# A change to a kernel

A Trainium2 kernel in Tile for eight cores. Each change is traced through the code before it is run; then its result is given, and at the end why.

## The inputs

From the reference program:

~~~python
kernel_name = 'mk_macaron_d1_jaxref_r8_60652c'
_drawn_inputs = setup_float32
def setup_float32(seed: int=0):
    np.random.seed(seed)
    _w = jnp.asarray
    def _L0_attn_setup():
        import jax, jax.numpy as jnp
        import numpy as np
        B, S, D = (4, 256, 128)
        key = jax.random.key(0)
        k1, k2, k3, k4 = jax.random.split(key, 4)
        x = jax.random.normal(k1, (B, S, D), dtype=jnp.float32)
        Qw = jax.random.normal(k2, (D, D), dtype=jnp.float32) / 40
        Kw = jax.random.normal(k3, (D, D), dtype=jnp.float32) / 40
        Vw = jax.random.normal(k4, (D, D), dtype=jnp.float32) / 40
        return {'x': x, 'Qw': Qw, 'Kw': Kw, 'Vw': Vw}
    _L0_attn_in = _L0_attn_setup()
    def _L0_ffn_setup():
        import jax, jax.numpy as jnp
        import numpy as np
        B, S, D, H, E = (2, 256, 128, 512, 8)
        key = jax.random.key(0)
        k0, k1, k2, k3 = jax.random.split(key, 4)
        x = jax.random.normal(k0, (B, S, D), dtype=jnp.float32)
        router_w = jax.random.normal(k1, (E, D), dtype=jnp.float32) * 0.02
        w1 = jax.random.normal(k2, (E, D, H), dtype=jnp.float32) * 0.02
        w2 = jax.random.normal(k3, (E, H, D), dtype=jnp.float32) * 0.02
        return {'x': x, 'router_w': router_w, 'w1': w1, 'w2': w2}
    _L0_ffn_in = _L0_ffn_setup()
    _d = {'L0_attn_x': _L0_attn_in['x'], 'L0_attn_Qw': _L0_attn_in['Qw'], 'L0_attn_Kw': _L0_attn_in['Kw'], 'L0_attn_Vw': _L0_attn_in['Vw'], 'L0_ffn_router_w': _L0_ffn_in['router_w'], 'L0_ffn_w1': _L0_ffn_in['w1'], 'L0_ffn_w2': _L0_ffn_in['w2']}
    _x0 = _d['L0_attn_x']
    _d['L0_attn_x'] = jax.random.normal(jax.random.fold_in(jax.random.key(0), 1), (4, 512, 128), dtype=_x0.dtype)
    del _x0
    return _d
def setup_float32(seed=0):
    import zlib
    import numpy as np
    out = dict(_drawn_inputs(seed))
    spreads = {}
    factors = {'L0_attn_Qw': 8.0, 'L0_attn_Kw': 8.0}
    for name, (base, spread) in spreads.items():
        noise = np.random.default_rng([zlib.crc32(name.encode()), seed]).standard_normal(out[name].shape)
        drawn = base * np.exp(spread * noise) if base else spread * noise
        out[name] = jnp.asarray(drawn.astype(out[name].dtype))
    for name, factor in factors.items():
        out[name] = (out[name] * factor).astype(out[name].dtype)
    return out
def setup_inputs():
    return {k: jnp.asarray(v).astype(jnp.bfloat16) for k, v in setup_float32(0).items()}
~~~

## The kernel

This version passes the check below.

~~~python
import numpy as np
import concourse.bass as bass
import concourse.tile as tile
from concourse import mybir
BF = mybir.dt.bfloat16
F32 = mybir.dt.float32
U32 = mybir.dt.uint32
ALU = mybir.AluOpType
ACTF = mybir.ActivationFunctionType
AX = mybir.AxisListType
NEG = -1.0e30
E_ = 8
def input_shard_spec():
    return {"L0_attn_x": (("core_a", "core_b"), "hbm", None)}
def kernel(tc, ins, outs):
    nc = tc.nc
    out = outs[0]
    x, qw, kw, vw = (ins[k] for k in ("L0_attn_x", "L0_attn_Qw", "L0_attn_Kw", "L0_attn_Vw"))
    rw, w1, w2 = (ins[k] for k in ("L0_ffn_router_w", "L0_ffn_w1", "L0_ffn_w2"))
    import contextlib
    with contextlib.ExitStack() as st:
        const = st.enter_context(tc.tile_pool(name="const", bufs=1))
        work = st.enter_context(tc.tile_pool(name="work", bufs=2))
        hpool = st.enter_context(tc.tile_pool(name="hpool", bufs=3))
        ph = st.enter_context(tc.tile_pool(name="ph", bufs=2, space=bass.MemoryType.PSUM))
        py = st.enter_context(tc.tile_pool(name="py", bufs=2, space=bass.MemoryType.PSUM))
        pt = st.enter_context(tc.tile_pool(name="pt", bufs=2, space=bass.MemoryType.PSUM))
        xt = const.tile([128, 2, 128], BF, name="xt")
        nc.sync.dma_start(out=xt[:], in_=x[:, :, :].rearrange("b (p j) d -> p (b j) d", j=2))
        rwt = const.tile([8, 128], BF, name="rwt")
        nc.scalar.dma_start(out=rwt[:], in_=rw[:, :])
        w1t, w2t = [], []
        for e in range(E_):
            a = const.tile([128, 512], BF, name=f"w1_{e}")
            b = const.tile([128, 4, 128], BF, name=f"w2_{e}")
            (nc.sync if e % 2 == 0 else nc.scalar).dma_start(out=a[:], in_=w1[e, :, :])
            (nc.scalar if e % 2 == 0 else nc.sync).dma_start(
                out=b[:], in_=w2[e, :, :].rearrange("(p c) d -> p c d", c=4))
            w1t.append(a)
            w2t.append(b)
        qkv = const.tile([128, 3, 128], BF, name="qkv")
        for i, w in enumerate((qw, kw, vw)):
            nc.sync.dma_start(out=qkv[:, i, :], in_=w[:, :])
        pmd = nc.inline_tensor(np.array([[0.0 if r % 2 else NEG] * 128 for r in range(8)], np.float32), name="pmtab")
        pid = nc.sync.partition_id()
        pm32 = const.tile([128, 1], F32, name="pm32")
        nc.sync.dma_start(out=pm32[:], in_=pmd[bass.ds(pid, 1), :].rearrange("a p -> p a"))
        ident = const.tile([128, 128], BF, name="ident")
        nc.gpsimd.memset(ident[:], 0.0)
        nc.gpsimd.affine_select(out=ident[:], in_=ident[:], compare_op=ALU.not_equal, fill=1.0, base=0,
                                pattern=[[-1, 128]], channel_multiplier=1)
        mk = const.tile([128, 2, 2, 128], BF, name="mk")
        mkT = const.tile([128, 2, 2, 128], BF, name="mkT")
        nc.gpsimd.memset(mk[:], 0.0)
        nc.gpsimd.memset(mkT[:], 0.0)
        for a in range(2):
            for b in range(2):
                nc.gpsimd.affine_select(out=mk[:, a, b, :], in_=mk[:, a, b, :], compare_op=ALU.is_ge, fill=NEG,
                                        base=a - b, pattern=[[-2, 128]], channel_multiplier=2)
                nc.gpsimd.affine_select(out=mkT[:, a, b, :], in_=mkT[:, a, b, :], compare_op=ALU.is_ge, fill=NEG,
                                        base=b - a, pattern=[[2, 128]], channel_multiplier=-2)
        ones = const.tile([128, 128], BF, name="ones")
        nc.gpsimd.memset(ones[:], 1.0)
        ebase = const.tile([128, 16], F32, name="ebase")
        nc.gpsimd.memset(ebase[:], float(np.e))
        mhalf = const.tile([128, 2], F32, name="mhalf")
        nc.gpsimd.memset(mhalf[:], -0.5)
        iot = const.tile([128, 8], F32, name="iot")
        nc.gpsimd.iota(out=iot[:], pattern=[[1, 8]], base=0, channel_multiplier=0, allow_small_or_imprecise_dtypes=True)
        pm = const.tile([128, 256], BF, name="pm")
        nc.vector.tensor_copy(out=pm[:], in_=pm32[:].to_broadcast([128, 256]))
        rps = pt.tile([128, 8], BF, name="rps", tag="pt")
        nc.tensor.transpose(rps[:], rwt[:], ident[:8, :8])
        rwT = const.tile([128, 8], BF, name="rwT")
        nc.vector.tensor_copy(out=rwT[:], in_=rps[:])
        qps = pt.tile([128, 2, 128], BF, name="qps", tag="pt")
        for i in range(2):
            nc.tensor.transpose(qps[:, i, :], qkv[:, i, :], ident[:])
        qkT = const.tile([128, 2, 128], BF, name="qkT")
        nc.vector.tensor_copy(out=qkT[:], in_=qps[:])
        mps = pt.tile([128, 128], F32, name="mps", tag="pt")
        nc.tensor.matmul(mps[:], lhsT=qkT[:, 0, :], rhs=qkT[:, 1, :], start=True, stop=True)
        Mt = const.tile([128, 128], BF, name="Mt")
        nc.vector.tensor_scalar(out=Mt[:], in0=mps[:], scalar1=float(128 ** -0.5), scalar2=None, op0=ALU.mult)
        def ln_T(src, name):
            mv = work.tile([128, 2, 2], F32, name="mv")
            xn = work.tile([128, 2, 128], BF, name="xn")
            rstd = work.tile([128, 2], F32, name="rstd")
            for j in range(2):
                bs = work.tile([128, 6], F32, name="bs")
                nc.vector.bn_stats(out=bs[:], in_=src[:, j, :])
                nc.vector.bn_aggr(out=mv[:, j, :], in_=bs[:])
            nc.vector.tensor_scalar(out=rstd[:], in0=mv[:, :, 1], scalar1=1e-5, scalar2=None, op0=ALU.add)
            nc.gpsimd.tensor_tensor(out=rstd[:], in0=rstd[:], in1=mhalf[:], op=ALU.pow)
            tp = pt.tile([128, 2, 128], BF, name="tp", tag="pt")
            for j in range(2):
                nc.vector.tensor_scalar(out=xn[:, j, :], in0=src[:, j, :], scalar1=mv[:, j, 0:1],
                                        scalar2=rstd[:, j:j + 1], op0=ALU.subtract, op1=ALU.mult)
                nc.tensor.transpose(tp[:, j, :], xn[:, j, :], ident[:])
            xT = const.tile([128, 256], BF, name=name)
            nc.vector.tensor_copy(out=xT[:], in_=tp[:].rearrange("p j t -> p (j t)"))
            return xT
        def router(xT):
            lp = pt.tile([128, 2, 8], F32, name="lp", tag="pt")
            for j in range(2):
                nc.tensor.matmul(lp[:, j, :], lhsT=xT[:, j * 128:(j + 1) * 128], rhs=rwT[:], start=True, stop=True)
            mx = work.tile([128, 2, 8], F32, name="mx")
            ix = work.tile([128, 2, 8], U32, name="ix")
            lg = work.tile([128, 2, 8], F32, name="lg")
            nc.vector.tensor_copy(out=lg[:], in_=lp[:])
            for j in range(2):
                nc.vector.max(out=mx[:, j, :], in_=lg[:, j, :])
                nc.vector.max_index(out=ix[:, j, :], in_max=mx[:, j, :], in_values=lg[:, j, :])
            ps = work.tile([128, 2, 8], F32, name="ps")
            nc.vector.tensor_tensor(out=ps[:], in0=mx[:], in1=mx[:, :, 0:1].to_broadcast([128, 2, 8]), op=ALU.subtract)
            nc.gpsimd.tensor_tensor(out=ps[:].rearrange("p a b -> p (a b)"), in0=ebase[:],
                                    in1=ps[:].rearrange("p a b -> p (a b)"), op=ALU.pow)
            z = work.tile([128, 2], F32, name="z")
            s = work.tile([128, 2], F32, name="s")
            nc.vector.tensor_reduce(out=z[:], in_=ps[:], axis=AX.X, op=ALU.add)
            nc.vector.tensor_reduce(out=s[:], in_=ps[:, :, 0:2], axis=AX.X, op=ALU.add)
            nc.vector.scalar_tensor_tensor(out=s[:], in0=z[:], scalar=1e-9, in1=s[:], op0=ALU.mult, op1=ALU.add)
            nc.vector.reciprocal(out=s[:], in_=s[:])
            ck = work.tile([128, 2, 2], F32, name="ck")
            nc.vector.scalar_tensor_tensor(out=ck[:], in0=ps[:, :, 0:2], scalar=0.5,
                                           in1=s[:].unsqueeze(2).to_broadcast([128, 2, 2]), op0=ALU.mult, op1=ALU.mult)
            oh = work.tile([128, 2, 2, 8], F32, name="oh")
            cw = work.tile([128, 2, 8], F32, name="cw")
            for j in range(2):
                for k in range(2):
                    nc.vector.tensor_copy(out=z[:, 0:1], in_=ix[:, j, k:k + 1])
                    nc.vector.tensor_scalar(out=oh[:, j, k, :], in0=iot[:], scalar1=z[:, 0:1],
                                            scalar2=ck[:, j, k:k + 1], op0=ALU.is_equal, op1=ALU.mult)
            nc.vector.tensor_tensor(out=cw[:], in0=oh[:, :, 0, :], in1=oh[:, :, 1, :], op=ALU.add)
            return cw
        def ffn(src, xT, cw, res, last):
            acc = src
            for e in range(E_):
                h = ph.tile([128, 4, 256], F32, name="h", tag="ph")
                for c in range(4):
                    nc.tensor.matmul(h[:, c, :], lhsT=w1t[e][:].rearrange("d (m c) -> d c m", c=4)[:, c, :],
                                     rhs=xT[:], start=True, stop=True)
                hT = hpool.tile([128, 4, 256], BF, name="hT")
                nc.scalar.activation(out=hT[:], in_=h[:], func=ACTF.Gelu)
                y = py.tile([128, 2, 128], F32, name="y", tag="py")
                nacc = res if e == E_ - 1 else work.tile([128, 2, 128], F32, name="acc")
                for j in range(2):
                    for c in range(4):
                        nc.tensor.matmul(y[:, j, :], lhsT=hT[:, c, j * 128:(j + 1) * 128], rhs=w2t[e][:, c, :],
                                         start=(c == 0), stop=(c == 3))
                for j in range(2):
                    nc.vector.scalar_tensor_tensor(out=nacc[:, j, :], in0=y[:, j, :], scalar=cw[:, j, e:e + 1],
                                                   in1=acc[:, j, :], op0=ALU.mult, op1=ALU.add)
                acc = nacc
        xT1 = ln_T(xt, "xT1")
        cw1 = router(xT1)
        x1 = const.tile([128, 2, 128], F32, name="x1")
        ffn(xt, xT1, cw1, x1, False)
        kT = ln_T(x1, "kT")
        every = const.tile([128, 8, 256], BF, name="every")
        with tc.collective(replica_groups=[list(range(8))], shared_outs=[every[:]], sems=1) as cc:
            (recv,) = cc.sems
            inc = cc.remote_dma_broadcast_einops(every[:], kT[:], remote_sem=recv, repeat="R p f -> S p R f")
            cc.wait_inc(recv, inc, acquire=[every[:]])
        kP = const.tile([128, 256], BF, name="kP")
        vpid = nc.vector.partition_id()
        peer = nc.vector.snap((vpid // 2) * 2 + (1 - vpid % 2))
        nc.vector.tensor_copy(out=kP[:], in_=every[:, bass.ds(peer, 1), :])
        qp = pt.tile([128, 256], F32, name="qp", tag="pt")
        nc.tensor.matmul(qp[:], lhsT=Mt[:], rhs=kT[:], start=True, stop=True)
        qT = const.tile([128, 256], BF, name="qT")
        nc.vector.tensor_copy(out=qT[:], in_=qp[:])
        keys = [kT, kP]
        S = ph.tile([128, 2, 512], F32, name="S", tag="ph")
        for j in range(2):
            q = qT[:, j * 128:(j + 1) * 128]
            nc.tensor.matmul(S[:, j, 0:256], lhsT=q, rhs=kT[:], start=True, stop=False)
            nc.tensor.matmul(S[:, j, 0:256], lhsT=ident[:], rhs=mk[:, j, :, :].rearrange("p a b -> p (a b)"),
                             start=False, stop=True)
            nc.tensor.matmul(S[:, j, 256:512], lhsT=q, rhs=kP[:], start=True, stop=False)
            nc.tensor.matmul(S[:, j, 256:512], lhsT=ident[:], rhs=pm[:], start=False, stop=True)
        nm = work.tile([128, 2], F32, name="nm")
        nc.vector.tensor_reduce(out=nm[:], in_=S[:], axis=AX.X, op=ALU.max, negate=True)
        dg = const.tile([128, 2, 128], BF, name="dg")
        for j in range(2):
            nc.vector.tensor_scalar(out=dg[:, j, :], in0=ident[:], scalar1=nm[:, j:j + 1], scalar2=None, op0=ALU.mult)
        ST = ph.tile([128, 4, 256], F32, name="ST", tag="ph")
        for kb in range(4):
            kk = keys[kb // 2][:, (kb % 2) * 128:(kb % 2 + 1) * 128]
            nc.tensor.matmul(ST[:, kb, :], lhsT=kk, rhs=qT[:], start=True, stop=False)
            nc.tensor.matmul(ST[:, kb, :], lhsT=ones[:], rhs=dg[:].rearrange("p a b -> p (a b)"), start=False, stop=False)
            rm = mkT[:, kb, :, :].rearrange("p a b -> p (a b)") if kb < 2 else pm[:]
            nc.tensor.matmul(ST[:, kb, :], lhsT=ident[:], rhs=rm, start=False, stop=True)
        V = const.tile([128, 4, 129], BF, name="V")
        nc.gpsimd.memset(V[:, :, 128:129], 1.0)
        vp = py.tile([128, 4, 128], F32, name="vp", tag="py")
        for kb in range(4):
            kk = keys[kb // 2][:, (kb % 2) * 128:(kb % 2 + 1) * 128]
            nc.tensor.matmul(vp[:, kb, :], lhsT=kk, rhs=qkv[:, 2, :], start=True, stop=True)
        nc.vector.tensor_copy(out=V[:, :, 0:128], in_=vp[:])
        PT = const.tile([128, 4, 256], BF, name="PT")
        nc.scalar.activation(out=PT[:], in_=ST[:], func=ACTF.Exp)
        x2 = const.tile([128, 2, 128], F32, name="x2")
        for j in range(2):
            o = pt.tile([128, 129], F32, name="o", tag="pt")
            for kb in range(4):
                nc.tensor.matmul(o[:], lhsT=PT[:, kb, j * 128:(j + 1) * 128], rhs=V[:, kb, :],
                                 start=(kb == 0), stop=(kb == 3))
            rl = work.tile([128, 1], F32, name="rl")
            nc.vector.reciprocal(out=rl[:], in_=o[:, 128:129])
            nc.vector.scalar_tensor_tensor(out=x2[:, j, :], in0=o[:, 0:128], scalar=rl[:], in1=x1[:, j, :],
                                           op0=ALU.mult, op1=ALU.add)
        xT3 = ln_T(x2, "xT3")
        cw3 = router(xT3)
        fin = const.tile([128, 256], BF, name="fin")
        ffn(x2, xT3, cw3, fin[:].rearrange("p (j d) -> p j d", j=2), True)
        allo = const.tile([128, 8, 256], BF, name="allo")
        with tc.collective(replica_groups=[list(range(8))], shared_outs=[allo[:]], sems=1) as cc:
            (recv,) = cc.sems
            inc = cc.remote_dma_broadcast_einops(allo[:], fin[:], remote_sem=recv, repeat="R p f -> S p R f")
            cc.wait_inc(recv, inc, acquire=[allo[:]])
        of = out[:, :, :].flatten().rearrange("(r p f) -> p r f", r=8, p=128)
        nc.sync.dma_start(out=of, in_=allo[:])
~~~

## The check

Each version is built for the chip and then run in the instruction-level simulator with its race detector on. The run must end, and the outputs must be finite and agree with the reference within bounds. A version can fail by a data race, a semaphore race, a deadlock, NaN or inf, wrong values, a read of memory that it has not written, or a refusal by the build. The simulator fills memory that was never written with NaN and refuses most reads of bytes that still belong to an earlier tile. Tile gives a tile its slot at its first write; tiles of one tag take their slots in the order in which the code first writes them, while other ready work may be reordered; a deadlock over slots is found when the kernel is built.

## Change 1, to the kernel above

~~~diff
--- before.py
+++ after.py
@@ -1,223 +1,334 @@
-import numpy as np
+import contextlib
 import concourse.bass as bass
 import concourse.tile as tile
 from concourse import mybir
+from concourse.libnrt import PhysicalAddress, get_dma_mask_from_physical, logical_to_physical_core_id
 BF = mybir.dt.bfloat16
 F32 = mybir.dt.float32
 U32 = mybir.dt.uint32
 ALU = mybir.AluOpType
 ACTF = mybir.ActivationFunctionType
 AX = mybir.AxisListType
+ET = mybir.EngineType
 NEG = -1.0e30
 E_ = 8
+STEP = 0.54
 def input_shard_spec():
-    return {"L0_attn_x": (("core_a", "core_b"), "hbm", None)}
+    return {"L0_attn_x": (("core_a", "core_b"), None, None)}
+def route(arm, rank):
+    log = arm.logical - arm.logical % 8 + rank
+    phys = logical_to_physical_core_id(log, arm.node_id_4)
+    dst = PhysicalAddress.from_phys(phys, node_id=arm.node_id_4)
+    return dict(pid=dst.pnc, routing_id=dst.rid,
+                dma_engine_mask=get_dma_mask_from_physical(int(arm) % 128, phys))
 def kernel(tc, ins, outs):
     nc = tc.nc
     out = outs[0]
     x, qw, kw, vw = (ins[k] for k in ("L0_attn_x", "L0_attn_Qw", "L0_attn_Kw", "L0_attn_Vw"))
     rw, w1, w2 = (ins[k] for k in ("L0_ffn_router_w", "L0_ffn_w1", "L0_ffn_w2"))
-    import contextlib
     with contextlib.ExitStack() as st:
         const = st.enter_context(tc.tile_pool(name="const", bufs=1))
         work = st.enter_context(tc.tile_pool(name="work", bufs=2))
-        hpool = st.enter_context(tc.tile_pool(name="hpool", bufs=3))
-        ph = st.enter_context(tc.tile_pool(name="ph", bufs=2, space=bass.MemoryType.PSUM))
+        hpool = st.enter_context(tc.tile_pool(name="hpool", bufs=4))
+        ph = st.enter_context(tc.tile_pool(name="ph", bufs=3, space=bass.MemoryType.PSUM))
         py = st.enter_context(tc.tile_pool(name="py", bufs=2, space=bass.MemoryType.PSUM))
-        pt = st.enter_context(tc.tile_pool(name="pt", bufs=2, space=bass.MemoryType.PSUM))
-        xt = const.tile([128, 2, 128], BF, name="xt")
-        nc.sync.dma_start(out=xt[:], in_=x[:, :, :].rearrange("b (p j) d -> p (b j) d", j=2))
-        rwt = const.tile([8, 128], BF, name="rwt")
-        nc.scalar.dma_start(out=rwt[:], in_=rw[:, :])
-        w1t, w2t = [], []
-        for e in range(E_):
-            a = const.tile([128, 512], BF, name=f"w1_{e}")
-            b = const.tile([128, 4, 128], BF, name=f"w2_{e}")
-            (nc.sync if e % 2 == 0 else nc.scalar).dma_start(out=a[:], in_=w1[e, :, :])
-            (nc.scalar if e % 2 == 0 else nc.sync).dma_start(
-                out=b[:], in_=w2[e, :, :].rearrange("(p c) d -> p c d", c=4))
-            w1t.append(a)
-            w2t.append(b)
-        qkv = const.tile([128, 3, 128], BF, name="qkv")
-        for i, w in enumerate((qw, kw, vw)):
-            nc.sync.dma_start(out=qkv[:, i, :], in_=w[:, :])
-        pmd = nc.inline_tensor(np.array([[0.0 if r % 2 else NEG] * 128 for r in range(8)], np.float32), name="pmtab")
-        pid = nc.sync.partition_id()
-        pm32 = const.tile([128, 1], F32, name="pm32")
-        nc.sync.dma_start(out=pm32[:], in_=pmd[bass.ds(pid, 1), :].rearrange("a p -> p a"))
-        ident = const.tile([128, 128], BF, name="ident")
-        nc.gpsimd.memset(ident[:], 0.0)
-        nc.gpsimd.affine_select(out=ident[:], in_=ident[:], compare_op=ALU.not_equal, fill=1.0, base=0,
-                                pattern=[[-1, 128]], channel_multiplier=1)
-        mk = const.tile([128, 2, 2, 128], BF, name="mk")
-        mkT = const.tile([128, 2, 2, 128], BF, name="mkT")
-        nc.gpsimd.memset(mk[:], 0.0)
-        nc.gpsimd.memset(mkT[:], 0.0)
-        for a in range(2):
-            for b in range(2):
-                nc.gpsimd.affine_select(out=mk[:, a, b, :], in_=mk[:, a, b, :], compare_op=ALU.is_ge, fill=NEG,
-                                        base=a - b, pattern=[[-2, 128]], channel_multiplier=2)
-                nc.gpsimd.affine_select(out=mkT[:, a, b, :], in_=mkT[:, a, b, :], compare_op=ALU.is_ge, fill=NEG,
-                                        base=b - a, pattern=[[2, 128]], channel_multiplier=-2)
-        ones = const.tile([128, 128], BF, name="ones")
-        nc.gpsimd.memset(ones[:], 1.0)
-        ebase = const.tile([128, 16], F32, name="ebase")
-        nc.gpsimd.memset(ebase[:], float(np.e))
-        mhalf = const.tile([128, 2], F32, name="mhalf")
-        nc.gpsimd.memset(mhalf[:], -0.5)
-        iot = const.tile([128, 8], F32, name="iot")
-        nc.gpsimd.iota(out=iot[:], pattern=[[1, 8]], base=0, channel_multiplier=0, allow_small_or_imprecise_dtypes=True)
-        pm = const.tile([128, 256], BF, name="pm")
-        nc.vector.tensor_copy(out=pm[:], in_=pm32[:].to_broadcast([128, 256]))
-        rps = pt.tile([128, 8], BF, name="rps", tag="pt")
-        nc.tensor.transpose(rps[:], rwt[:], ident[:8, :8])
-        rwT = const.tile([128, 8], BF, name="rwT")
-        nc.vector.tensor_copy(out=rwT[:], in_=rps[:])
-        qps = pt.tile([128, 2, 128], BF, name="qps", tag="pt")
-        for i in range(2):
-            nc.tensor.transpose(qps[:, i, :], qkv[:, i, :], ident[:])
-        qkT = const.tile([128, 2, 128], BF, name="qkT")
-        nc.vector.tensor_copy(out=qkT[:], in_=qps[:])
-        mps = pt.tile([128, 128], F32, name="mps", tag="pt")
-        nc.tensor.matmul(mps[:], lhsT=qkT[:, 0, :], rhs=qkT[:, 1, :], start=True, stop=True)
-        Mt = const.tile([128, 128], BF, name="Mt")
-        nc.vector.tensor_scalar(out=Mt[:], in0=mps[:], scalar1=float(128 ** -0.5), scalar2=None, op0=ALU.mult)
-        def ln_T(src, name):
-            mv = work.tile([128, 2, 2], F32, name="mv")
-            xn = work.tile([128, 2, 128], BF, name="xn")
-            rstd = work.tile([128, 2], F32, name="rstd")
-            for j in range(2):
-                bs = work.tile([128, 6], F32, name="bs")
-                nc.vector.bn_stats(out=bs[:], in_=src[:, j, :])
-                nc.vector.bn_aggr(out=mv[:, j, :], in_=bs[:])
-            nc.vector.tensor_scalar(out=rstd[:], in0=mv[:, :, 1], scalar1=1e-5, scalar2=None, op0=ALU.add)
-            nc.gpsimd.tensor_tensor(out=rstd[:], in0=rstd[:], in1=mhalf[:], op=ALU.pow)
-            tp = pt.tile([128, 2, 128], BF, name="tp", tag="pt")
-            for j in range(2):
-                nc.vector.tensor_scalar(out=xn[:, j, :], in0=src[:, j, :], scalar1=mv[:, j, 0:1],
-                                        scalar2=rstd[:, j:j + 1], op0=ALU.subtract, op1=ALU.mult)
-                nc.tensor.transpose(tp[:, j, :], xn[:, j, :], ident[:])
-            xT = const.tile([128, 256], BF, name=name)
-            nc.vector.tensor_copy(out=xT[:], in_=tp[:].rearrange("p j t -> p (j t)"))
-            return xT
-        def router(xT):
-            lp = pt.tile([128, 2, 8], F32, name="lp", tag="pt")
-            for j in range(2):
-                nc.tensor.matmul(lp[:, j, :], lhsT=xT[:, j * 128:(j + 1) * 128], rhs=rwT[:], start=True, stop=True)
-            mx = work.tile([128, 2, 8], F32, name="mx")
-            ix = work.tile([128, 2, 8], U32, name="ix")
-            lg = work.tile([128, 2, 8], F32, name="lg")
-            nc.vector.tensor_copy(out=lg[:], in_=lp[:])
-            for j in range(2):
-                nc.vector.max(out=mx[:, j, :], in_=lg[:, j, :])
-                nc.vector.max_index(out=ix[:, j, :], in_max=mx[:, j, :], in_values=lg[:, j, :])
-            ps = work.tile([128, 2, 8], F32, name="ps")
-            nc.vector.tensor_tensor(out=ps[:], in0=mx[:], in1=mx[:, :, 0:1].to_broadcast([128, 2, 8]), op=ALU.subtract)
-            nc.gpsimd.tensor_tensor(out=ps[:].rearrange("p a b -> p (a b)"), in0=ebase[:],
-                                    in1=ps[:].rearrange("p a b -> p (a b)"), op=ALU.pow)
-            z = work.tile([128, 2], F32, name="z")
-            s = work.tile([128, 2], F32, name="s")
-            nc.vector.tensor_reduce(out=z[:], in_=ps[:], axis=AX.X, op=ALU.add)
-            nc.vector.tensor_reduce(out=s[:], in_=ps[:, :, 0:2], axis=AX.X, op=ALU.add)
-            nc.vector.scalar_tensor_tensor(out=s[:], in0=z[:], scalar=1e-9, in1=s[:], op0=ALU.mult, op1=ALU.add)
-            nc.vector.reciprocal(out=s[:], in_=s[:])
-            ck = work.tile([128, 2, 2], F32, name="ck")
-            nc.vector.scalar_tensor_tensor(out=ck[:], in0=ps[:, :, 0:2], scalar=0.5,
-                                           in1=s[:].unsqueeze(2).to_broadcast([128, 2, 2]), op0=ALU.mult, op1=ALU.mult)
-            oh = work.tile([128, 2, 2, 8], F32, name="oh")
-            cw = work.tile([128, 2, 8], F32, name="cw")
-            for j in range(2):
-                for k in range(2):
-                    nc.vector.tensor_copy(out=z[:, 0:1], in_=ix[:, j, k:k + 1])
-                    nc.vector.tensor_scalar(out=oh[:, j, k, :], in0=iot[:], scalar1=z[:, 0:1],
-                                            scalar2=ck[:, j, k:k + 1], op0=ALU.is_equal, op1=ALU.mult)
-            nc.vector.tensor_tensor(out=cw[:], in0=oh[:, :, 0, :], in1=oh[:, :, 1, :], op=ALU.add)
-            return cw
-        def ffn(src, xT, cw, res, last):
-            acc = src
-            for e in range(E_):
-                h = ph.tile([128, 4, 256], F32, name="h", tag="ph")
-                for c in range(4):
-                    nc.tensor.matmul(h[:, c, :], lhsT=w1t[e][:].rearrange("d (m c) -> d c m", c=4)[:, c, :],
-                                     rhs=xT[:], start=True, stop=True)
-                hT = hpool.tile([128, 4, 256], BF, name="hT")
-                nc.scalar.activation(out=hT[:], in_=h[:], func=ACTF.Gelu)
-                y = py.tile([128, 2, 128], F32, name="y", tag="py")
-                nacc = res if e == E_ - 1 else work.tile([128, 2, 128], F32, name="acc")
-                for j in range(2):
+        pt = st.enter_context(tc.tile_pool(name="pt", bufs=3, space=bass.MemoryType.PSUM))
+        def ct(shape, dt, name):
+            return const.tile(shape, dt, name=name)
+        xt = ct([128, 2, 2, 128], BF, "xt")
+        rwt = ct([8, 128], BF, "rwt")
+        qkv = ct([128, 3, 128], BF, "qkv")
+        w1t = [ct([128, 512], BF, f"w1_{e}") for e in range(E_)]
+        w2t = [ct([128, 4, 128], BF, f"w2_{e}") for e in range(E_)]
+        ident = ct([128, 128], BF, "ident")
+        mhalf = ct([128, 2], F32, "mhalf")
+        iot = ct([128, 8], F32, "iot")
+        ones = ct([128, 128], BF, "ones")
+        mk = ct([128, 2, 128], BF, "mk")
+        mkT = ct([128, 2, 128], BF, "mkT")
+        pm = ct([128, 2, 128], BF, "pm")
+        V = ct([128, 4, 129], BF, "V")
+        rwT = ct([128, 8], BF, "rwT")
+        Mt = ct([128, 128], BF, "Mt")
+        qkT = ct([128, 2, 128], BF, "qkT")
+        x1 = ct([128, 2, 128], F32, "x1")
+        x2 = ct([128, 2, 128], F32, "x2")
+        xT1 = ct([128, 2, 128], BF, "xT1")
+        xT3 = ct([128, 2, 128], BF, "xT3")
+        qT = ct([128, 2, 128], BF, "qT")
+        own = [ct([128, 128], BF, f"own{t}") for t in range(2)]
+        prr = [ct([128, 128], BF, f"prr{t}") for t in range(2)]
+        allo = [ct([128, 8, 128], BF, f"allo{t}") for t in range(2)]
+        wu = ct([128, 1], F32, "wu")
+        for t in range(2):
+            nc.vector.memset(allo[t][:], 0.0)
+        with tc.collective(replica_groups=[list(range(8))],
+                           shared_outs=[prr[0][:], prr[1][:], allo[0][:], allo[1][:]], sems=4) as cc, \
+                tc.manual_schedule(engines={ET.PE, ET.Activation, ET.DVE, ET.Pool, ET.SP}):
+            nc.sync.dma_start(out=xt[:].rearrange("p t h d -> p t (h d)"),
+                              in_=x[:, :, :].rearrange("b (t p h) d -> p (b t) (h d)", t=2, h=2))
+            nc.scalar.dma_start(out=w1t[0][:], in_=w1[0, :, :])
+            nc.scalar.dma_start(out=rwt[:], in_=rw[:, :])
+            nc.sync.dma_start(out=w2t[0][:], in_=w2[0, :, :].rearrange("(p c) d -> p c d", c=4))
+            for e in range(1, E_):
+                nc.sync.dma_start(out=w1t[e][:], in_=w1[e, :, :])
+                nc.sync.dma_start(out=w2t[e][:], in_=w2[e, :, :].rearrange("(p c) d -> p c d", c=4))
+                if e == 5:
+                    for i, w in enumerate((qw, kw, vw)):
+                        nc.sync.dma_start(out=qkv[:, i, :], in_=w[:, :])
+            vpid = nc.vector.partition_id()
+            hv = nc.vector.snap(vpid % 2)
+            nc.gpsimd.memset(ident[:], 0.0)
+            nc.gpsimd.memset(mhalf[:], -0.5)
+            nc.gpsimd.affine_select(out=ident[:], in_=ident[:], compare_op=ALU.not_equal, fill=1.0, base=0,
+                                    pattern=[[-1, 128]], channel_multiplier=1)
+            nc.gpsimd.iota(out=iot[:], pattern=[[1, 8]], base=0, channel_multiplier=0,
+                           allow_small_or_imprecise_dtypes=True)
+            nc.scalar.activation(out=wu[:], in_=mhalf[:, 0:1], func=ACTF.Gelu)
+            def late_consts():
+                nc.gpsimd.memset(ones[:], 1.0)
+                nc.gpsimd.memset(V[:, :, 128:129], 1.0)
+                for m, s in ((mk, 1), (mkT, -1)):
+                    nc.gpsimd.memset(m[:], 0.0)
+                    for i in range(2):
+                        nc.gpsimd.affine_select(out=m[:, i, :], in_=m[:, i, :], compare_op=ALU.is_ge, fill=NEG,
+                                                base=i - 1, pattern=[[-s, 128]], channel_multiplier=s)
+            def rw_transpose():
+                rps = pt.tile([128, 8], BF, name="rps", tag="pt")
+                nc.tensor.transpose(rps[:], rwt[:], ident[:8, :8])
+                nc.vector.tensor_copy(out=rwT[:], in_=rps[:])
+            events = []
+            def at(t, fn):
+                events.append((t, len(events), fn))
+            def ln(T, src, dst, after=None):
+                c = {}
+                def a():
+                    c["mv"] = work.tile([128, 2], F32, name="mv")
+                    c["rstd"] = work.tile([128, 1], F32, name="rstd")
+                    bs = work.tile([128, 6], F32, name="bs")
+                    nc.vector.bn_stats(out=bs[:], in_=src)
+                    nc.vector.bn_aggr(out=c["mv"][:], in_=bs[:])
+                    nc.vector.tensor_scalar(out=c["rstd"][:], in0=c["mv"][:, 1:2], scalar1=1e-5, scalar2=None,
+                                            op0=ALU.add)
+                def b():
+                    nc.gpsimd.tensor_tensor(out=c["rstd"][:], in0=c["rstd"][:], in1=mhalf[:, 0:1], op=ALU.pow)
+                def d():
+                    c["xn"] = work.tile([128, 128], BF, name="xn")
+                    nc.vector.tensor_scalar(out=c["xn"][:], in0=src, scalar1=c["mv"][:, 0:1], scalar2=c["rstd"][:],
+                                            op0=ALU.subtract, op1=ALU.mult)
+                def e():
+                    c["tp"] = pt.tile([128, 128], BF, name="tp", tag="pt")
+                    nc.tensor.transpose(c["tp"][:], c["xn"][:], ident[:])
+                def f():
+                    nc.vector.tensor_copy(out=dst, in_=c["tp"][:])
+                at(T, a)
+                at(T + 0.45, b)
+                at(T + 1.05, d)
+                at(T + 1.35, e)
+                at(T + 1.5, f)
+                return T + 1.75
+            def router(T, xT, cw):
+                c = {}
+                def mm():
+                    c["lp"] = pt.tile([128, 8], F32, name="lp", tag="pt")
+                    nc.tensor.matmul(c["lp"][:], lhsT=xT, rhs=rwT[:], start=True, stop=True)
+                def top():
+                    for n, sh, dt in (("mx", 8, F32), ("ix", 8, U32), ("ixf", 2, F32), ("lg", 8, F32), ("th", 8, F32),
+                                      ("ps", 8, F32), ("z", 1, F32), ("s", 1, F32), ("ck", 2, F32)):
+                        c[n] = work.tile([128, sh], dt, name=n)
+                    c["oh"] = work.tile([128, 2, 8], F32, name="oh")
+                    nc.vector.tensor_copy(out=c["lg"][:], in_=c["lp"][:])
+                    nc.vector.max(out=c["mx"][:], in_=c["lg"][:])
+                    nc.vector.tensor_scalar(out=c["th"][:], in0=c["mx"][:], scalar1=c["mx"][:, 0:1], scalar2=None,
+                                            op0=ALU.subtract)
+                def tanh():
+                    nc.scalar.activation(out=c["th"][:], in_=c["th"][:], func=ACTF.Tanh, scale=0.5)
+                def idx():
+                    nc.vector.max_index(out=c["ix"][:], in_max=c["mx"][:], in_values=c["lg"][:])
+                    nc.vector.tensor_copy(out=c["ixf"][:], in_=c["ix"][:, 0:2])
+                def fin():
+                    th, ps, z, s, ck, oh = (c[n] for n in ("th", "ps", "z", "s", "ck", "oh"))
+                    nc.vector.tensor_scalar(out=ps[:], in0=th[:], scalar1=-1.0, scalar2=1.0, op0=ALU.mult, op1=ALU.add)
+                    nc.vector.reciprocal(out=ps[:], in_=ps[:])
+                    nc.vector.scalar_tensor_tensor(out=ps[:], in0=th[:], scalar=1.0, in1=ps[:], op0=ALU.add,
+                                                   op1=ALU.mult)
+                    nc.vector.tensor_reduce(out=z[:], in_=ps[:], axis=AX.X, op=ALU.add)
+                    nc.vector.tensor_tensor(out=s[:], in0=ps[:, 0:1], in1=ps[:, 1:2], op=ALU.add)
+                    nc.vector.scalar_tensor_tensor(out=s[:], in0=z[:], scalar=1e-9, in1=s[:], op0=ALU.mult,
+                                                   op1=ALU.add)
+                    nc.vector.reciprocal(out=s[:], in_=s[:])
+                    nc.vector.tensor_scalar(out=ck[:], in0=ps[:, 0:2], scalar1=s[:], scalar2=0.5, op0=ALU.mult,
+                                            op1=ALU.mult)
+                    for k in range(2):
+                        nc.vector.tensor_scalar(out=oh[:, k, :], in0=iot[:], scalar1=c["ixf"][:, k:k + 1],
+                                                scalar2=ck[:, k:k + 1], op0=ALU.is_equal, op1=ALU.mult)
+                    nc.vector.tensor_tensor(out=cw[:], in0=oh[:, 0, :], in1=oh[:, 1, :], op=ALU.add)
+                at(T, mm)
+                at(T + 0.15, top)
+                at(T + 0.6, tanh)
+                at(T + 0.65, idx)
+                at(T + 1.0, fin)
+                return T + 2.6
+            class Piece:
+                def __init__(self, src, xT, cw, res):
+                    self.src, self.xT, self.cw, self.res = src, xT, cw, res
+                    self.acc, self.y, self.hT = src, None, {}
+                def head(self, e):
+                    h = ph.tile([128, 4, 128], F32, name="h", tag="ph")
                     for c in range(4):
-                        nc.tensor.matmul(y[:, j, :], lhsT=hT[:, c, j * 128:(j + 1) * 128], rhs=w2t[e][:, c, :],
+                        nc.tensor.matmul(h[:, c, :], lhsT=w1t[e][:].rearrange("d (m c) -> d c m", c=4)[:, c, :],
+                                         rhs=self.xT, start=True, stop=True)
+                    hT = hpool.tile([128, 4, 128], BF, name="hT")
+                    nc.scalar.activation(out=hT[:], in_=h[:], func=ACTF.Gelu)
+                    self.hT[e] = hT
+                def tail(self, e):
+                    if e % 2 == 0:
+                        self.y = py.tile([128, 2, 128], F32, name="y", tag="py")
+                    hT = self.hT.pop(e)
+                    y = self.y
+                    for c in range(4):
+                        nc.tensor.matmul(y[:, e % 2, :], lhsT=hT[:, c, :], rhs=w2t[e][:, c, :],
                                          start=(c == 0), stop=(c == 3))
-                for j in range(2):
-                    nc.vector.scalar_tensor_tensor(out=nacc[:, j, :], in0=y[:, j, :], scalar=cw[:, j, e:e + 1],
-                                                   in1=acc[:, j, :], op0=ALU.mult, op1=ALU.add)
-                acc = nacc
-        xT1 = ln_T(xt, "xT1")
-        cw1 = router(xT1)
-        x1 = const.tile([128, 2, 128], F32, name="x1")
-        ffn(xt, xT1, cw1, x1, False)
-        kT = ln_T(x1, "kT")
-        every = const.tile([128, 8, 256], BF, name="every")
-        with tc.collective(replica_groups=[list(range(8))], shared_outs=[every[:]], sems=1) as cc:
-            (recv,) = cc.sems
-            inc = cc.remote_dma_broadcast_einops(every[:], kT[:], remote_sem=recv, repeat="R p f -> S p R f")
-            cc.wait_inc(recv, inc, acquire=[every[:]])
-        kP = const.tile([128, 256], BF, name="kP")
-        vpid = nc.vector.partition_id()
-        peer = nc.vector.snap((vpid // 2) * 2 + (1 - vpid % 2))
-        nc.vector.tensor_copy(out=kP[:], in_=every[:, bass.ds(peer, 1), :])
-        qp = pt.tile([128, 256], F32, name="qp", tag="pt")
-        nc.tensor.matmul(qp[:], lhsT=Mt[:], rhs=kT[:], start=True, stop=True)
-        qT = const.tile([128, 256], BF, name="qT")
-        nc.vector.tensor_copy(out=qT[:], in_=qp[:])
-        keys = [kT, kP]
-        S = ph.tile([128, 2, 512], F32, name="S", tag="ph")
-        for j in range(2):
-            q = qT[:, j * 128:(j + 1) * 128]
-            nc.tensor.matmul(S[:, j, 0:256], lhsT=q, rhs=kT[:], start=True, stop=False)
-            nc.tensor.matmul(S[:, j, 0:256], lhsT=ident[:], rhs=mk[:, j, :, :].rearrange("p a b -> p (a b)"),
-                             start=False, stop=True)
-            nc.tensor.matmul(S[:, j, 256:512], lhsT=q, rhs=kP[:], start=True, stop=False)
-            nc.tensor.matmul(S[:, j, 256:512], lhsT=ident[:], rhs=pm[:], start=False, stop=True)
-        nm = work.tile([128, 2], F32, name="nm")
-        nc.vector.tensor_reduce(out=nm[:], in_=S[:], axis=AX.X, op=ALU.max, negate=True)
-        dg = const.tile([128, 2, 128], BF, name="dg")
-        for j in range(2):
-            nc.vector.tensor_scalar(out=dg[:, j, :], in0=ident[:], scalar1=nm[:, j:j + 1], scalar2=None, op0=ALU.mult)
-        ST = ph.tile([128, 4, 256], F32, name="ST", tag="ph")
-        for kb in range(4):
-            kk = keys[kb // 2][:, (kb % 2) * 128:(kb % 2 + 1) * 128]
-            nc.tensor.matmul(ST[:, kb, :], lhsT=kk, rhs=qT[:], start=True, stop=False)
-            nc.tensor.matmul(ST[:, kb, :], lhsT=ones[:], rhs=dg[:].rearrange("p a b -> p (a b)"), start=False, stop=False)
-            rm = mkT[:, kb, :, :].rearrange("p a b -> p (a b)") if kb < 2 else pm[:]
-            nc.tensor.matmul(ST[:, kb, :], lhsT=ident[:], rhs=rm, start=False, stop=True)
-        V = const.tile([128, 4, 129], BF, name="V")
-        nc.gpsimd.memset(V[:, :, 128:129], 1.0)
-        vp = py.tile([128, 4, 128], F32, name="vp", tag="py")
-        for kb in range(4):
-            kk = keys[kb // 2][:, (kb % 2) * 128:(kb % 2 + 1) * 128]
-            nc.tensor.matmul(vp[:, kb, :], lhsT=kk, rhs=qkv[:, 2, :], start=True, stop=True)
-        nc.vector.tensor_copy(out=V[:, :, 0:128], in_=vp[:])
-        PT = const.tile([128, 4, 256], BF, name="PT")
-        nc.scalar.activation(out=PT[:], in_=ST[:], func=ACTF.Exp)
-        x2 = const.tile([128, 2, 128], F32, name="x2")
-        for j in range(2):
-            o = pt.tile([128, 129], F32, name="o", tag="pt")
-            for kb in range(4):
-                nc.tensor.matmul(o[:], lhsT=PT[:, kb, j * 128:(j + 1) * 128], rhs=V[:, kb, :],
-                                 start=(kb == 0), stop=(kb == 3))
-            rl = work.tile([128, 1], F32, name="rl")
-            nc.vector.reciprocal(out=rl[:], in_=o[:, 128:129])
-            nc.vector.scalar_tensor_tensor(out=x2[:, j, :], in0=o[:, 0:128], scalar=rl[:], in1=x1[:, j, :],
-                                           op0=ALU.mult, op1=ALU.add)
-        xT3 = ln_T(x2, "xT3")
-        cw3 = router(xT3)
-        fin = const.tile([128, 256], BF, name="fin")
-        ffn(x2, xT3, cw3, fin[:].rearrange("p (j d) -> p j d", j=2), True)
-        allo = const.tile([128, 8, 256], BF, name="allo")
-        with tc.collective(replica_groups=[list(range(8))], shared_outs=[allo[:]], sems=1) as cc:
-            (recv,) = cc.sems
-            inc = cc.remote_dma_broadcast_einops(allo[:], fin[:], remote_sem=recv, repeat="R p f -> S p R f")
-            cc.wait_inc(recv, inc, acquire=[allo[:]])
-        of = out[:, :, :].flatten().rearrange("(r p f) -> p r f", r=8, p=128)
-        nc.sync.dma_start(out=of, in_=allo[:])
+                    if e % 2:
+                        for k in (e - 1, e):
+                            if k == E_ - 1:
+                                nacc = self.res
+                            else:
+                                nt = work.tile([128, 128], F32, name="acc", tag="acc", bufs=4)
+                                nacc = nt[:]
+                            nc.vector.scalar_tensor_tensor(out=nacc, in0=y[:, k % 2, :], scalar=self.cw[:, k:k + 1],
+                                                           in1=self.acc, op0=ALU.mult, op1=ALU.add)
+                            self.acc = nacc
+            def ffn(T, steps, step=STEP, lag=2):
+                end = {}
+                for i, (p, e) in enumerate(steps):
+                    at(T + i * step, lambda p=p, e=e: p.head(e))
+                    at(T + (i + lag) * step + 0.01, lambda p=p, e=e: p.tail(e))
+                    end[p] = T + (i + lag) * step + 1.0
+                return end
+            def exchange(t):
+                for arm in tc.SwitchCoreId([ET.Pool], n=256):
+                    r = route(arm, (arm.logical % 8) ^ 1)
+                    cc.remote_dma(prr[t][:], own[t][:], remote_sem=cc.sems[t], **r)
+                    cc.wait_inc(cc.sems[t], bin(r["dma_engine_mask"]).count("1"), acquire=[prr[t][:]])
+            def gather(t):
+                for arm in tc.SwitchCoreId([ET.Pool], n=256):
+                    rank = arm.logical % 8
+                    if rank:
+                        cc.remote_dma(allo[t][:, rank, :], allo[t][:, 0, :], remote_sem=cc.sems[2 + t],
+                                      **route(arm, 0))
+                    else:
+                        n = 0
+                        for r in range(1, 8):
+                            src = logical_to_physical_core_id(arm.logical + r, arm.node_id_4)
+                            n += bin(get_dma_mask_from_physical(src, int(arm) % 128)).count("1")
+                        cc.wait_inc(cc.sems[2 + t], n, acquire=[allo[t][:]])
+                ov = out[:, :, :].rearrange("b (t p h) d -> t p b (h d)", t=2, h=2)[t]
+                nc.sync.dma_start(out=ov, in_=allo[t][:].rearrange("p (b h) d -> p b (h d)", h=2))
+            def build_M():
+                qps = pt.tile([128, 2, 128], BF, name="qps", tag="pt")
+                for i in range(2):
+                    nc.tensor.transpose(qps[:, i, :], qkv[:, i, :], ident[:])
+                nc.vector.tensor_copy(out=qkT[:], in_=qps[:])
+                mps = pt.tile([128, 128], F32, name="mps", tag="pt")
+                nc.tensor.matmul(mps[:], lhsT=qkT[:, 0, :], rhs=qkT[:, 1, :], start=True, stop=True)
+                nc.vector.tensor_scalar(out=Mt[:], in0=mps[:], scalar1=float(128 ** -0.5), scalar2=None, op0=ALU.mult)
+            def peer_masks():
+                nc.vector.tensor_copy(out=pm[:, 0, :], in_=mk[:, bass.ds(hv, 1), :])
+                nc.vector.tensor_copy(out=pm[:, 1, :], in_=mkT[:, bass.ds(hv, 1), :])
+            def attn(T, t, xfer):
+                c = {}
+                ks = [(own[0], mk[:, 1, :], mkT[:, 1, :]), (prr[0], pm[:, 0, :], pm[:, 1, :])]
+                if t:
+                    ks = [(own[0], None, None), (prr[0], None, None)] + \
+                         [(own[1], mk[:, 1, :], mkT[:, 1, :]), (prr[1], pm[:, 0, :], pm[:, 1, :])]
+                n = len(ks)
+                q = qT[:, t, :]
+                def scores(i):
+                    key, m, _ = ks[i]
+                    nc.tensor.matmul(c["S"][:, i, :], lhsT=q, rhs=key[:], start=True, stop=m is None)
+                    if m is not None:
+                        nc.tensor.matmul(c["S"][:, i, :], lhsT=ident[:], rhs=m, start=False, stop=True)
+                def scoresT(i):
+                    key, _, mT = ks[i]
+                    nc.tensor.matmul(c["ST"][:, i, :], lhsT=key[:], rhs=q, start=(i == 0), stop=False)
+                    if mT is not None:
+                        nc.tensor.matmul(c["ST"][:, i, :], lhsT=ident[:], rhs=mT, start=False, stop=False)
+                def value(i):
+                    c["v"] = pt.tile([128, 128], F32, name="vp", tag="pt")
+                    nc.tensor.matmul(c["v"][:], lhsT=ks[i][0][:], rhs=qkv[:, 2, :], start=True, stop=True)
+                    nc.vector.tensor_copy(out=V[:, i, 0:128], in_=c["v"][:])
+                def p1():
+                    c["q"] = pt.tile([128, 128], F32, name="qp", tag="pt")
+                    nc.tensor.matmul(c["q"][:], lhsT=Mt[:], rhs=own[t][:], start=True, stop=True)
+                    nc.vector.tensor_copy(out=q, in_=c["q"][:])
+                    value(n - 2)
+                def p2():
+                    c["S"] = pt.tile([128, n, 128], F32, name="S", tag="pt")
+                    c["ST"] = pt.tile([128, n, 128], F32, name="ST", tag="pt")
+                    for i in range(n - 1):
+                        scores(i)
+                        scoresT(i)
+                def p3():
+                    scores(n - 1)
+                    scoresT(n - 1)
+                    nm = work.tile([128, 1], F32, name="nm")
+                    dg = work.tile([128, 128], BF, name="dg")
+                    nc.vector.tensor_reduce(out=nm[:], in_=c["S"][:].rearrange("p a b -> p (a b)"), axis=AX.X,
+                                            op=ALU.max, negate=True)
+                    nc.vector.tensor_scalar(out=dg[:], in0=ident[:], scalar1=nm[:], scalar2=None, op0=ALU.mult)
+                    c["dg"] = dg
+                    value(n - 1)
+                def p4():
+                    nc.tensor.matmul(c["ST"][:], lhsT=ones[:],
+                                     rhs=c["dg"][:].unsqueeze(1).to_broadcast([128, n, 128]), start=False, stop=True)
+                    c["PT"] = work.tile([128, n, 128], BF, name=f"PT{t}")
+                    nc.scalar.activation(out=c["PT"][:], in_=c["ST"][:], func=ACTF.Exp)
+                def p5():
+                    o = pt.tile([128, 129], F32, name="o", tag="pt")
+                    for i in range(n):
+                        nc.tensor.matmul(o[:], lhsT=c["PT"][:, i, :], rhs=V[:, i, :], start=(i == 0),
+                                         stop=(i == n - 1))
+                    rl = work.tile([128, 1], F32, name="rl")
+                    nc.vector.reciprocal(out=rl[:], in_=o[:, 128:129])
+                    nc.vector.scalar_tensor_tensor(out=x2[:, t, :], in0=o[:, 0:128], scalar=rl[:], in1=x1[:, t, :],
+                                                   op0=ALU.mult, op1=ALU.add)
+                at(T, lambda: exchange(t))
+                at(T + 0.05, p1)
+                at(T + 0.4, p2)
+                at(T + xfer, p3)
+                at(T + xfer + 0.95 + 0.3 * t, p4)
+                at(T + xfer + 1.5 + 0.5 * t, p5)
+                return T + xfer + 2.2 + 0.5 * t
+            def chain(T, t, cw):
+                T = ln(T, x1[:, t, :], own[t][:])
+                T = attn(T, t, 1.4)
+                T = ln(T, x2[:, t, :], xT3[:, t, :])
+                router(T + 0.02, xT3[:, t, :], cw)
+                return T
+            cw1 = [ct([128, 8], F32, f"cw1_{t}") for t in range(2)]
+            cw3 = [ct([128, 8], F32, f"cw3_{t}") for t in range(2)]
+            xsrc = [xt[:, t, bass.ds(hv, 1), :].rearrange("p a d -> p (a d)") for t in range(2)]
+            A1 = Piece(xsrc[0], xT1[:, 0, :], cw1[0], x1[:, 0, :])
+            B1 = Piece(xsrc[1], xT1[:, 1, :], cw1[1], x1[:, 1, :])
+            A2 = Piece(x2[:, 0, :], xT3[:, 0, :], cw3[0], allo[0][:, 0, :])
+            B2 = Piece(x2[:, 1, :], xT3[:, 1, :], cw3[1], allo[1][:, 0, :])
+            T0 = 2.3
+            at(0.0, rw_transpose)
+            Ta = ln(T0, xsrc[0], xT1[:, 0, :])
+            router(Ta + 0.02, xT1[:, 0, :], cw1[0])
+            Tb = ln(T0 + 0.6, xsrc[1], xT1[:, 1, :])
+            at(Ta, late_consts)
+            router(Ta + 2.4, xT1[:, 1, :], cw1[1])
+            at(Ta + 2.9, peer_masks)
+            s1 = [(A1, 0), (A1, 1), (B1, 0), (A1, 2), (A1, 3), (B1, 1), (A1, 4), (A1, 5), (B1, 2), (A1, 6), (A1, 7)] + \
+                 [(B1, e) for e in range(3, 8)]
+            end = ffn(Ta + 0.05, s1)
+            at(Ta + 10 * STEP, build_M)
+            Ta = chain(end[A1], 0, cw3[0])
+            Tb = chain(end[B1], 1, cw3[1])
+            end = ffn(Ta, [(A2, e) for e in range(8)] + [(B2, e) for e in range(8)])
+            at(end[A2], lambda: gather(0))
+            at(end[B2], lambda: gather(1))
+            for _, _, fn in sorted(events, key=lambda v: v[:2]):
+                fn()
~~~

### Trace

1. Hunks in order.
- Imports and `route`: physical core ids and DMA masks, all at build time.
- `input_shard_spec`: dim 1 is no longer split, so each core holds 512 rows.
- Pools: `hpool` 4, `ph` 3, `py` 2, `pt` 3.
- Const tiles are now named through `ct`; `allo` is memset to 0.
- One collective has four semaphores and `manual_schedule` over five engines.
- LN, router, FFN and attention are split into timed events per half `t`; `fin()` is reached in sorted order.
- The broadcasts become `exchange` (pair) and `gather` (to rank 0).
- Softmax in the router uses Tanh; the peer mask comes from `mk[:, bass.ds(hv, 1), :]`.

2. PSUM space. `h` is 4*128*4 = 2048 B, one bank, times 3. `y` is padded to one bank, times 2. The largest `pt` tile is `S`/`ST` at n=4, 2048 B, times 3. The sum is 8 banks, exactly the PSUM size the Trainium skill gives. It fits.

3. Token layout. `"b (t p h) d -> p (b t) (h d)"` gives token t*256+2p+h, 2*128*2 = 512 rows. A core takes h = `vpid % 2`. The old code's `peer` flips the low bit of the id, so pair members share a batch. The output view `"b (t p h) d -> t p b (h d)"` against `"p (b h) d"` puts rank r at b=r//2, h=r%2. Consistent.

4. Masks. `mk[:, i]` keeps i-1+p-j >= 0. Own keys need p >= j: index 1. For h=0 the peer key is 2j+1, so p > j: index 0 = hv. For h=1 the peer key 2j needs j <= p: index 1 = hv. `mkT` has the signs swapped, with key on the partition. For t=1, keys `own[0]` and `prr[0]` are wholly in the past: None. Correct.

5. Router. With th = tanh(d/2), (1+th)/(1-th) = exp(d); d <= 0 keeps 1-th >= 1. No division by zero. The later normalisation is unchanged in meaning.

6. Are accumulation groups in one bank safe? In `S` each `scores(i)` closes before the next start. In `ST` only i=0 has `start`; that clears the whole bank's bits, so columns for i=1..3 overwrite first and then add, as the Trainium skill's PSUM page describes. The `ones` matmul then adds over all n*128 <= 512 columns with bits set. `scoresT(n-1)` in `p3` comes before it. In `y`, half 1 starts after half 0 has stopped, and nothing adds to half 0 later. Sound.

7. Could a read come before its write in the sorted order? With Ta = first LN end: A's `fin` at Ta+1.02, its first odd tail at Ta+0.05+3*0.54+0.01 = Ta+1.68. B's `fin` at Ta+3.4; B's first odd tail is at i=5, Ta+3.84. B's xT1 is written at Ta+0.35, its first head at Ta+1.13. `late_consts` Ta, `peer_masks` Ta+2.9. `build_M` Ta+5.4, used only after `end[A1]` = Ta+7.53.
Let E = `end[A1]`; `end[B1]` = E+2.7. A2 starts E+7.1, its router `fin` E+8.12, its odd tail E+8.73. B: xT3 at E+10.05, first B2 head E+11.42, `fin` E+11.32, odd tail E+13.04. Every write comes first.

8. `pt` slots, three, in write order near the overlap: S_A, ST_A (E+2.15), v_A (3.15), tp_B (4.05), qp_B, v_B (4.5), o_A (4.65), S_B, ST_B (4.85), v_B (5.85), tp_A (6.70), lp_A (7.12), o_B (7.85). tp_B takes S_A's slot, last read at 3.15. qp_B can take v_A's slot, also last read at 3.15. S_B, ST_B: three tiles are needed at once with v_B; tp_A reuses S_B, read at 5.85. lp_A can take v_B's slot, also read at 5.85. Order is all that counts. Closed.

9. `py`: A01, B0-, A23, B closes at i=5, A45, B2 opens at i=8, A67, B3 closes at i=11. At most two open. `hpool`: head i+2 precedes tail i, three live out of four.

10. `acc`, four slots. Sequence a0 a1 a2 a3 b0 b1 a4 a5 a6 b2. Under strict rotation b2 would land on slot 1, which b1 holds and b2 reads. Is that a self-wait? Slots are handed out from a free pool at first write. At b2 only b1 is live; a6 was consumed by A1's result. A slot is free, and no more than three are ever live. Closed on the free pool.

11. Two-deep `work` tags. LN A and B overlap pairwise only; routers A and B likewise. `PT0`/`PT1` have separate names. Nothing needs a third.

12. Exchange. The semaphores are one per use: `sems[0]`, `sems[1]` for pairs, `sems[2]`, `sems[3]` for gathers. No wait can be met by another step's increments. `prr` has no local access before the acquire. PE reads `prr[0]` first in `p3` of t=0, after `cc.wait_inc(..., acquire=[prr[t][:]])`. Is the count right? It uses this core's mask towards the peer, whereas arrivals follow the peer's mask towards this core. For a partner pair the two should have equally many bits; the mask function is not printed. In `gather` the root sums the masks with the sender first, matching the sender's own call.

13. Deadlock across cores. Pool sends before waiting in `exchange`; own[1] depends on Pool work after exchange 0, which each core reaches alike. Non-root cores do not wait in `gather`; the root's wait at E+12.96 follows the last Pool LN op at E+9.0. No cycle.

14. `allo`. The root writes `allo[t][:, 0, :]` by VectorE; remote writes land in slots 1..7, other bytes. The memset comes before the collective opens, and `allo` is a shared output of it. A non-root sender reads slot 0 after its tail, and its output DMA only reads as well.
On non-root cores `out` gets zeros in seven slots. Is that copy compared? The lines that collect the output are not printed. The zero memset shows that these copies are meant only to be finite.

15. Operand legality. `xsrc` and `pm` use a VectorE register only in VectorE instructions. Pool touches no PSUM: pow, affine_select, iota and memset are all on SBUF. Transposes write BF tiles from BF input. `wu` reads `mhalf`, memset earlier on Pool.

16. Weighing. No step ends in a certain failure. Residual doubts are the mask count in `exchange` and outputs on non-zero ranks. The riskiest new access is the PE read of `prr[t]` in `p3`, closed by the acquire on `sems[t]`. The forecast is that the version passes.

Verdict before the run: it passes the check (chance of passing: 73 in 100).

### Result

The version passed the check.

## Why change 1 passed

A near version failed with a data race:

~~~text
concourse.bass_interp.WorkerRaceCondition: Worker process crashed during simulation: 1 (exit code 1)
Worker 1 raised bass_rust.RaceCondition: Multi-core race on allo0_151: prior op issued by core 0, current op issued by core 5 (detected on core 0)
WRITE(allo0_151) without proper synchronization with prior op WRITE(allo0_151) which is core 0 Pool instruction #20, but this WRITE is only synchronized with core 0 Pool instructions through #4.
Prior Instruction I-233 :  PL Memset wait:S[DMAHOSTGEN0_88]>=16 out=[dt.bfloat16@allo0_151_set+128:[[1024, 128], [1, 896]]] mode=Const constant=0  layer=timed_kernel
[cut]
~~~

From that version to this one:

~~~diff
--- before.py
+++ after.py
@@ -61,4 +61,6 @@
         allo = [ct([128, 8, 128], BF, f"allo{t}") for t in range(2)]
         wu = ct([128, 1], F32, "wu")
+        for t in range(2):
+            nc.vector.memset(allo[t][:], 0.0)
         with tc.collective(replica_groups=[list(range(8))],
                            shared_outs=[prr[0][:], prr[1][:], allo[0][:], allo[1][:]], sems=4) as cc, \
@@ -92,6 +94,4 @@
                         nc.gpsimd.affine_select(out=m[:, i, :], in_=m[:, i, :], compare_op=ALU.is_ge, fill=NEG,
                                                 base=i - 1, pattern=[[-s, 128]], channel_multiplier=s)
-                for t in range(2):
-                    nc.gpsimd.memset(allo[t][:, 1:, :], 0.0)
             def rw_transpose():
                 rps = pt.tile([128, 8], BF, name="rps", tag="pt")
~~~

The easiest place to break was the ownership of `allo` across cores. Each non-root core pushes into core 0's `allo[t][:, rank, :]`, so core 0's zero fill must be ordered before writes that other cores issue. Here the fill is `nc.vector.memset(allo[t][:], 0.0)`, placed before `with tc.collective(...)`, which lists `allo[0][:], allo[1][:]` in `shared_outs`.

The near version cleared slots 1 to 7 inside the block, in `late_consts`, with `nc.gpsimd.memset(allo[t][:, 1:, :], 0.0)`. Its message names that instruction: core 0 `PL Memset`, Pool instruction #20, with 896 = 7*128 elements per partition. Core 5's write was "only synchronized with core 0 Pool instructions through #4".

The rule, read from the message and the two placements: without a later signal from the receiver that the sender has waited for, a remote write is ordered only after what the receiver did before the collective opened to its peers; a local write made later inside the block is then not covered. That entry is what orders the fill in the passing version is likely, since the code of `tc.collective` is not printed.

After entry, core 0 writes only slot 0 of `allo` locally. Its output DMA reads the peers' slots after `acquire=[allo[t][:]]`.

On a chip. No chip run of this version is shown, and a pass in the simulator leaves that open.

The trace in hindsight. The forecast was right. Step 14 decided it: "The memset comes before the collective opens, and `allo` is a shared output of it"; the near version's race is on this placement. Step 16 ranked `prr[t]` as the riskiest access instead, although its acquire does close that read.

False, step 13: "the root's wait at E+12.96 follows the last Pool LN op". `cc.wait_inc` there executes nothing and holds no engine; only this core's later accesses to `allo[t]`, and the end of the kernel, wait. "Pool sends before waiting in `exchange`" has the same fault: Pool does not wait for the arrival there either; later accesses to `prr[t]`, and the end of the kernel, do. Also in 13, `gather(0)` is queued at E+7.1+9*0.54+1 = E+12.96, but `gather(1)` at E+17.28, so one wait of two was counted.

A slip, step 7: the first odd tail of B2 is at E+7.1+11*0.54+0.01 = E+13.05, not E+13.04; the order holds.

Step 10 leans on an unprinted slot allocator; step 12 on the unprinted mask function. The pass settles both for the simulator, and step 14's doubt about non-root outputs.

To carry over. When peers push into a buffer listed in `shared_outs`, check that every local write to the bytes they target that comes ahead of the acquire, a zero fill included, stands before the collective is entered, or is complete before a signal that the sender waits for before it pushes.
